# A change to a kernel

A Trainium2 kernel in raw Bass. Each change is traced through the code before it is run; then its result is given, and at the end why.

## The inputs

From the reference program:

~~~python
kernel_name = 'mk_xattn_seq_d1_seqx_r4_1eb0af'
~~~

The reference program's inputs, by name, type and shape:

~~~text
x: float32 [16, 128, 320]
ctx_768: float32 [16, 128, 192]
L0_xattn_Wq: float32 [320, 320]
L0_xattn_Wk: float32 [192, 320]
L0_xattn_Wv: float32 [192, 320]
L0_xattn_Wq_ca: float32 [4, 320]
L0_xattn_Wk_ca: float32 [192, 320]
L0_xattn_Wv_ca: float32 [192, 320]
L0_xattn_Wout: float32 [320, 320]
L0_xattn_b_out: float32 [320]
~~~

## The kernel

This version passes the check below. Parts that the changes do not touch are left out, as marked.

~~~python
from contextlib import ExitStack
import concourse.bass as bass
from concourse import mybir
F32 = mybir.dt.float32
F32R = mybir.dt.float32r
BF16 = mybir.dt.bfloat16
U32 = mybir.dt.uint32
ACT = mybir.ActivationFunctionType
ALU = mybir.AluOpType
AX = mybir.AxisListType
B, S, HID = 16, 128, 320
CAD, T = 192, 4
HEADS = 8
D = HID // HEADS
SCALE = float(D) ** -0.5
KEYS = S - T
PAIRS = B // 2
KC = 3 * D
NC = 3
PAD = KC * NC
HT = HEADS * T
XP = 128
XC = 3
CP = 2
QC = 2 * KC
KL = HID - QC
# ... lines 27 to 30 left out
Q_SLOTS, K_SLOTS = (0, 0, 1), (0, 1, 0)
STACK = 16 * 9
# ... lines 33 to 38 left out
BIAS_ROW = 96
# ... lines 40 to 46 left out
        self.j, self.a, self.b, self.kind = j, a, b, kind
        self.par = b % 2
    def lin(self, per, off=0):
        if self.a == 0:
            return per * self.b + off
        return self.j * (per * self.a) + (per * self.b + off)
    def half(self, per, off=0):
# ... lines 54 to 58 left out
class Ring:
    def __init__(self, prologue, first, mid, last, epilogue):
        self.lists = dict(prologue=prologue, first=first, mid=mid, last=last, epilogue=epilogue)
    def no(self, at, name):
        n = {k: len(v) for k, v in self.lists.items()}
        if at == "prologue":
            k = self.lists["prologue"].index(name)
            return k, k % 2
        if at == "epilogue":
            k = n["prologue"] + n["first"] + (PAIRS - 2) * n["mid"] + n["last"]
            k += self.lists["epilogue"].index(name)
            return k, k % 2
        k = self.lists[at.kind].index(name)
        if at.kind == "first":
            k += n["prologue"]
            return k, k % 2
        k += n["prologue"] + n["first"] - n["mid"]
        return at.lin(n["mid"], k), (n["mid"] * at.b + k) % 2
    def ago(self, at, name):
        if at.kind == "first":
            return self.no("prologue", name)
        mid, back = self.lists["mid"], len(self.lists["mid"]) - self.lists["mid"].index(name)
        assert mid[-back:] == self.lists["first"][-back:]
        start = len(self.lists["prologue"]) + len(self.lists["first"]) - len(mid)
        return at.lin(len(mid), start - back), (len(mid) * at.b + start - back) % 2
LATE_D = [["v2T"], ["VW0", "VW1"], ["VW2", "VW3"], ["CA1"]]
def of_a(end, front):
    return end * ["P3T"] + front * ["QM", "QT01", "MT", "XG", "V0", "V1"]
def of_d(late, end, front):
    return (end * ["hsT0"] + ["PV0"] + late * LATE_D[0] + end * ["out0"]
# ... lines 89 to 97 stand in the diff
    with ExitStack() as stack:
        def sb(name, shape, dt=F32):
            return stack.enter_context(nc.sbuf_tensor(name, shape, dt))
        def ps(name, dt=F32):
            return stack.enter_context(nc.psum_tensor(name, [128, 512], dt))
        def sem(name):
            return stack.enter_context(nc.semaphore(name))
        wq = sb("wq", [XP, XC, QW])
        probsT = wq[:].rearrange("p c n -> p (c n)")[:, 0:HEADS * S].rearrange("p (h n) -> p h n", h=HEADS)
        wqT = sb("wqT", [XP, NC, PAD])
        probs = wqT[:].rearrange("p c n -> p (c n)")[:, 0:HEADS * S].rearrange("p (h n) -> p h n", h=HEADS)
        raw_kv = sb("raw_kv", [XP, 2 * CP * HID])
        wk = raw_kv[:, 0:CP * HID].rearrange("p (c n) -> p c n", c=CP)
        wv = raw_kv[:, CP * HID:].rearrange("p (c n) -> p c n", c=CP)
        hs = raw_kv[:, 0:2 * XC * XP].rearrange("p (b n) -> p b n", b=2)
        by_head = raw_kv[:, 2 * XC * XP:2 * XC * XP + 2 * HEADS * HT] \
            .rearrange("p (b h n) -> p b h n", b=2, h=HEADS)
# ... lines 115 to 121 stand in the diff
        wk_r = sb("wk_r", [XP, 2 * CP - 1, HID], F32R)
        wv_r = sb("wv_r", [XP, 2 * CP - 1, HID], F32R)
# ... lines 124 to 130 stand in the diff
        ca_rest = sb("ca_rest", [S, B * T])
        ca_parts = sb("ca_parts", [S, 2, B * T], BF16)
        ca_stack = sb("ca_stack", [S, B, 4, 32], BF16)
        ca_rows = sb("ca_rows", [128, B, S], BF16)
        ca_now = sb("ca_now", [128, 2, 4, S], BF16)
        ca_less = sb("ca_less", [128, 4, S], BF16)
        k2_blocks = sb("k2_blocks", [KC, NC, B, 3 * T])
        v2_blocks = sb("v2_blocks", [KC, NC, B, HT])
        g_blocks = sb("g_blocks", [KC, NC, B, 3, HT])
        vw_parts = [sb(f"vw_part{i}", [128, B // 4, HID], F32R) for i in range(2)]
        vw_stack = sb("vw_stack", [128, B, HID], F32R)
        x_sb = sb("x_sb", [S, 2, 2, HID])
        x_h = sb("x_h", [KC, NC, 2 * S])
        xT = sb("xT", [XP, XC, 2 * S])
        ctxT = sb("ctxT", [XP, CP, 2 * S])
        xT_r = [sb(f"xT_r{i}", [XP, XC, 2 * S], F32R) for i in range(2)]
        ctxT_r = [sb(f"ctxT_r{i}", [XP, CP, 2 * S], F32R) for i in range(2)]
        q_parts = [sb(f"q_part{i}", [KC, NC, 2 * S], F32R) for i in range(2)]
        k_parts = [sb(f"k_part{i}", [KC, NC, 2 * KEYS], F32R) for i in range(2)]
# ... lines 150 to 155 stand in the diff
        m_parts = sb("m_parts", [S, 2, 2 * HT], BF16)
        m_stack = sb("m_stack", [S, 2, HEADS, 32], BF16)
        m_rows = sb("m_rows", [128, 2, 2, S], BF16)
        neg_max = sb("neg_max", [S, HEADS])
        max_rest = sb("max_rest", [S, HEADS])
        recip = sb("recip", [S, 2, HEADS])
        xg = sb("xg", [S, 2, HEADS, HT + 1])
        hsT_r = [sb(f"hsT_r{i}", [XP, 2, XC, S], F32R) for i in range(2)]
        scores3 = sb("scores3", [S, 2, HT])
# ... lines 165 to 168 left out
        p3 = sb("p3", [S, 2, HT])
        probs3 = sb("probs3", [S, 2, 4, HT], F32R)
        probs3T = sb("probs3T", [128, 2, S], F32R)
        scores = [ps("scores0"), ps("scores1")]
# ... lines 173 to 195 left out
        w_parts = sem("w_parts")
# ... lines 197 to 200 left out
        q_low = sem("q_low")
        k_high = sem("k_high")
        q_stacked = sem("q_stacked")
        k_stacked = sem("k_stacked")
# ... lines 205 to 219 left out
        d_drained = sem("d_drained")
        scored = sem("scored")
# ... lines 222 to 225 left out
        exped = sem("exped")
# ... lines 227 to 238 left out
        def g_out(masked, src, r):
            for c in range(NC):
                heads = 3 if c < 2 else 2
# ... lines 242 to 253 left out
        def unit(at, k):
            return at.lin(4, k)
# ... lines 256 to 264 left out
        def _(sp):
            def load_x(row, par):
                sp.dma_start(x_sb[:, par], x[bass.ds(row, 2)].rearrange("b s h -> s b h")) \
                    .then_inc(loaded_x[par], 16)
# ... lines 269 to 272 left out
            def load_ctx(pair):
                sp.dma_start(ctxT[:].rearrange("p c n -> p (c n)"),
                             ctx_cols[bass.ds(pair, 1)].rearrange("o p n -> (o p) n")) \
                    .then_inc(loaded_ctx, 16)
            def load_xh(pair):
                sp.dma_start(x_h[:].rearrange("p c n -> p (c n)"),
                             x_heads[bass.ds(pair, 1)].rearrange("o p n -> (o p) n")) \
                    .then_inc(loaded_xh, 16)
            def store(b, row):
                sp.dma_start(out[bass.ds(row, 1)].rearrange("b s h -> (b s) h"), out_sb[:, b, :]) \
                    .then_inc(out_free[b], 16)
            def stack_heads(parts, slots, stack_sb, done):
                for slot, part in enumerate(slots):
                    for j in range(3):
                        chunks = NC if j < HEADS - 6 else NC - 1
                        sp.dma_start(
                            stack_sb[D * slot:D * slot + D].bitcast(F32)[:, 3 * j:3 * j + chunks, :]
                                .rearrange("p h n -> p (h n)"),
                            parts[part][D * j:D * j + D].bitcast(F32)[:, 0:chunks, :]
                                .rearrange("p c n -> p (c n)")).then_inc(done, 16)
            load_xT(0)
            sp.dma_start(caQ[:, :], ca_picked).then_inc(loaded_ca, 16)
            load_ctx(0)
            sp.dma_start(caT[:], ca_cols).then_inc(loaded_caT, 16)
            sp.dma_start(wk_ca[:], Wk_ca).then_inc(loaded_wk_ca, 16)
            sp.dma_start(wk[:], Wk).then_inc(loaded_wk, 16)
            sp.dma_start(wv[:], Wv).then_inc(loaded_wv, 16)
            load_xh(0)
            sp.dma_start(wv_ca[:], Wv_ca).then_inc(loaded_wv_ca, 16)
# ... lines 302 to 316 stand in the diff
                return value if isinstance(value, int) else sp.snap(value)
            def body(at):
                more, ahead = at.kind != "last", at.a != 0 or at.b + 2 < PAIRS
                first = at.kind == "first"
                if not first:
                    before = [fixed(at.lin(2, b - 2)) for b in range(2)]
                    out_made = [fixed(RING_D.no(at, f"out{b}")[0] + 1) for b in range(2)]
                    if more:
# ... lines 325 to 331 stand in the diff
                    ctx_done = fixed(at.lin(CTX_SPLIT, 2 * CTX_SPLIT))
                    xg_made = fixed(RING_A.no(at, "XG")[0] + 1)
                if not first:
                    for b in range(2):
                        sp.wait_ge(d_drained, out_made[b])
                        store(b, before[b])
                    if more:
                        load_x(row, 1 - at.par)
                if more and ahead:
                    sp.wait_ge(x_split, x_done)
                    load_xT(pair)
                    sp.wait_ge(ctx_split, ctx_done)
                    load_ctx(pair)
                if more:
                    sp.wait_ge(d_drained, k_made)
                    stack_heads(k_parts, K_SLOTS, k_stack[1 - at.par], k_stacked)
                    sp.wait_ge(q_low, q_made)
                    stack_heads(q_parts, Q_SLOTS, q_stack[1 - at.par], q_stacked)
                if more and ahead:
                    sp.wait_ge(a_filled, xg_made)
                    load_xh(pair)
# ... lines 353 to 358 stand in the diff
                body(At(j, 2, 2, "mid"))
            body(At(0, 0, PAIRS - 3, "mid"))
            body(At(0, 0, PAIRS - 2, "mid"))
            body(At(0, 0, PAIRS - 1, "last"))
            for b in range(2):
                sp.wait_ge(d_drained, RING_D.no("epilogue", f"out{b}")[0] + 1)
                store(b, B - 2 + b)
            for b in range(2):
                sp.wait_ge(out_free[b], 16 * (PAIRS + 1))
        @block.gpsimd
        def _(pool):
# ... lines 370 to 380 left out
            gp.memset(zeros[:], 0.0).then_inc(zeroed, 1)
            gp.memset(xg[:, :, :, HT:HT + 1], 1.0).then_inc(made, 1)
# ... lines 383 to 385 left out
            def split(src, rest, parts, base, done):
                gp.tensor_tensor(parts[:, 0, :], src, zeros[:, 0:2 * HT], ALU.add).then_inc(done, 1)
                pool.wait_ge(done, base + 1)
                gp.tensor_tensor(rest[:, :], src, parts[:, 0, :], ALU.subtract).then_inc(done, 1)
                pool.wait_ge(done, base + 2)
                gp.tensor_tensor(parts[:, 1, :], rest[:, :], zeros[:, 0:2 * HT], ALU.add) \
                    .then_inc(done, 1)
                pool.wait_ge(done, base + 3)
# ... lines 394 to 405 left out
            def stack_m(at):
                base = at.lin(9, 9)
                pool.wait_ge(a_drained, RING_A.no(at, "MT")[0] + 1)
# ... lines 409 to 418 left out
            def low_weight(w, parts, full, n):
                pool.wait_ge(w_high, n)
                gp.tensor_tensor(parts[:, full + 1:], w[:, 0:full], parts[:, 0:full], ALU.subtract) \
                    .then_inc(w_parts, 1)
                pool.wait_ge(w_parts, 2 * n - 1)
                gp.tensor_tensor(parts[64:XP, full], w[64:XP, full], parts[64:XP, full],
                                 ALU.subtract).then_inc(w_parts, 1)
                pool.wait_ge(w_parts, 2 * n)
# ... lines 427 to 433 left out
            def body(at):
# ... lines 435 to 438 left out
                else:
                    pool.wait_ge(d_drained, RING_D.ago(at, "PV3")[0] + 1)
# ... lines 441 to 444 left out
                if at.kind == "first":
                    pool.wait_ge(d_drained, RING_D.no(at, "VW3")[0] + 1)
                    stack_values(gp, 0)
                pool.wait_ge(d_drained, RING_D.no(at, "PV2")[0] + 1)
                twice(0)
                if at.kind == "last":
                    pool.wait_ge(d_drained, RING_D.no(at, "PV3")[0] + 1)
# ... lines 452 to 454 left out
        def _(act):
            def copy(dst, src, scale=1.0):
                return nc.scalar.activation(dst, src, ACT.Copy, scale=scale)
            def piece(at, name):
                n, bank = RING_A.no(at, name)
# ... lines 460 to 462 left out
            act.dma_start(hmask[:].rearrange("p c h t -> p (c h t)"), masks_in) \
                .then_inc(loaded_own, 16)
            act.dma_start(wqT[0:KC], WqT).then_inc(loaded_wqT, 16)
            act.wait_ge(loaded_xT, 16)
            copy(xT_r[0][:], xT[:]).then_inc(x_split, 1)
            act.wait_ge(loaded_wq, 16)
            copy(wq_r[:, 0:XC], wq[:]).then_inc(wq_split, 1)
            act.wait_ge(loaded_ctx, 16)
            copy(ctxT_r[0][:], ctxT[:]).then_inc(ctx_split, 1)
            def high_weight(w, parts, full):
                copy(parts[:, 0:full + 1], w[:]).then_inc(w_high, 1)
            act.wait_ge(loaded_wk, 16)
            high_weight(wk, wk_r, CP - 1)
            def setup(r):
                act.wait_ge(loaded_own, 16)
                act.wait_ge(g_filled, r + 1)
                g_out(copy, scores[1] if r == 0 else turned[1], r) \
                    .then_inc(g0_made if r == 0 else g2_made, 1)
            def front(at, name):
                par = 0 if at == "prologue" else 1 - at.par
                src = piece(at, name)
                if name == "MT":
                    ins = copy(m[:, :].rearrange("k (b n) -> k b n", b=2),
                               src[:, 0:2 * XP].rearrange("k (b n) -> k b n", b=2)[:, :, M_ROW:])
                elif name == "XG":
# ... lines 488 to 507 stand in the diff
                    ins = copy(k_parts[0][:, 0:2, :], bank_d[bank][0:KC, 0:4 * KEYS]
                               .rearrange("p (c n) -> p c n", c=2))
                ins.then_inc(k_high, 1)
            def values(src, par, b):
                copy(v_sb[0:KEYS, par, b, :, 0:D],
                     src[0:KEYS, 0:HID].rearrange("k (h d) -> k h d", h=HEADS)).then_inc(a_drained, 1)
            def values_before(at, b):
                n, bank = RING_A.ago(at, f"V{b}")
                act.wait_ge(a_filled, n + 1)
                values(bank_a[bank], at.par, b)
            def high_x(at):
                act.wait_ge(a_filled, RING_A.ago(at, "QT01")[0] + 1)
                act.wait_ge(loaded_xT, at.lin(16, 32))
                copy(xT_r[0][:], xT[:]).then_inc(x_split, 1)
            def high_ctx(at):
                act.wait_ge(a_filled, RING_A.ago(at, "V1")[0] + 1)
                act.wait_ge(loaded_ctx, at.lin(16, 32))
                copy(ctxT_r[0][:], ctxT[:]).then_inc(ctx_split, 1)
            def high_hidden(at, b):
                if b == 0:
                    n, bank = RING_D.no(at, "hsT0")
                    act.wait_ge(d_filled, n + 1)
                    src = bank_d[bank]
                else:
                    act.wait_ge(hidden_turned, at.lin(1))
                    src = scores[1]
                copy(hsT_r[0][:, b], src[:, 0:XC * S].rearrange("p (c n) -> p c n", c=XC)) \
# ... lines 535 to 541 left out
            def exps(n, keys):
                for half in range(2):
                    act.wait_ge(maxed, n * 2 + (half + 1))
                    for h in range(4 * half, 4 * half + 4):
                        k = h % 4
                        last = nc.scalar.activation(
                            probs[:, h, 0:keys], scores[half][:, k * keys:(k + 1) * keys], ACT.Exp,
                            bias=neg_max[:, h:h + 1])
                    last.then_inc(exped, 1)
            def turned_copy(n, keys):
                for half in range(2):
                    act.wait_ge(turned_full, n * 2 + (half + 1))
                    copy(probsT[0:keys, 4 * half:4 * half + 4, :],
                         turned[half][0:keys, :].rearrange("k (h q) -> k h q", h=4)) \
# ... lines 556 to 569 stand in the diff
            def exps3(at):
                act.wait_ge(less3_made, at.lin(1, 1))
                nc.scalar.activation(exp3[:], less3[:], ACT.Exp, scale=SCALE).then_inc(exp3_made, 1)
            def copy_probs3(at):
                src = piece(at, "P3T")
                copy(probs3T[:, :, :], src[:, 0:2 * S].rearrange("p (b n) -> p b n", b=2)) \
                    .then_inc(a_drained, 1)
            def body(at):
                more, first = at.kind != "last", at.kind == "first"
                if first:
                    exps_turned(unit(at, 0))
                if more:
# ... lines 582 to 585 left out
                if more:
                    high_ctx(at)
                if first:
                    act.wait_ge(loaded_wout, 16)
                    high_weight(wout, wout_r, XC - 1)
                if not first:
                    exps_turned(unit(at, 0))
                if not first:
                    high_hidden(at, 0)
                    copy_probs3(at)
                    high_hidden(at, 1)
# ... lines 597 to 602 stand in the diff
                    front(at, "QM")
                    front(at, "QT01")
                    front(at, "MT")
                turned_copy(unit(at, 2), KEYS)
                if more:
                    exps3(at)
                exps(unit(at, 3), KEYS)
                if more:
                    front(at, "XG")
                else:
                    exps3(at)
                turned_copy(unit(at, 3), KEYS)
            pairs(act, body)
            for b in range(2):
                act.wait_ge(last_turned, b + 1)
                copy(hsT_r[0][:, b], scores[b][:, 0:XC * S].rearrange("p (c n) -> p c n", c=XC)) \
# ... lines 619 to 622 left out
        def _(dve):
            v = nc.vector
            def copy(dst, src):
                return v.tensor_copy(dst, src)
            def piece(at, name):
                n, bank = RING_D.no(at, name)
# ... lines 629 to 642 left out
            def low_x():
                dve.wait_ge(x_split, 1)
                v.tensor_tensor(xT_r[1][:], xT[:], xT_r[0][:], ALU.subtract).then_inc(x_split, XC)
# ... lines 646 to 676 left out
            def g_heads():
                dve.wait_ge(g_filled, 2)
                for c in range(NC):
                    width = T * (3 if c < 2 else 2)
                    shape = [KC, B, 3, width]
                    last = v.tensor_tensor(
# ... lines 683 to 687 left out
            def pick_first(src):
                for j in range(4):
                    rows = slice(32 * j, 32 * j + 32)
                    copy(ca_now[rows, :, j, :], src[rows].bitcast(BF16)[:, 0:2 * S]
                         .rearrange("p (b q) -> p b q", b=2))
            def pick_ca(row):
                for j in range(4):
                    rows = slice(32 * j, 32 * j + 32)
                    copy(ca_now[rows, :, j, :], ca_rows[rows, bass.ds(row, 2), :])
            def late(at, step):
                for name in LATE_D[step]:
                    src = piece(at, name)
                    if name == "v2T":
                        for c in range(NC):
                            rows = KC if c < NC - 1 else BIAS_ROW
                            ins = v.tensor_tensor(
                                v2_blocks[0:rows, c].rearrange("p b (h t) -> p b h t", h=HEADS),
                                src[0:rows, c * B * T:(c + 1) * B * T]
                                    .rearrange("p (b t) -> p b t", b=B)
                                    .unsqueeze(2).broadcast_to([rows, B, HEADS, T]),
                                hmask[0:rows, c].unsqueeze(1).broadcast_to([rows, B, HEADS, T]),
                                ALU.mult)
                    elif name == "CA1":
                        ins = ca_rows_out(src, 1)
                    else:
                        n = int(name[2])
                        copy(vw_parts[0][:, n, :], src[:, 0:HID]).then_inc(vw_high, 1)
                        dve.wait_ge(vw_high, n + 1)
                        ins = v.tensor_tensor(vw_parts[1][:, n, :], src[:, 0:HID],
                                              vw_parts[0][:, n, :], ALU.subtract)
                    ins.then_inc(d_drained, 1)
            def low_q(at, name):
                n, bank = RING_A.no(at, name)
                dve.wait_ge(a_drained, n + 1)
                c = slice(0, 2) if name == "QT01" else slice(2, 3)
                rows = KC if name == "QT01" else KL
                v.scalar_tensor_tensor(q_parts[1][0:rows, c, :],
                                       bank_a[bank][0:rows, 0:(c.stop - c.start) * 2 * S]
                                       .rearrange("p (c n) -> p c n", n=2 * S), SCALE,
                                       q_parts[0][0:rows, c, :], ALU.mult, ALU.subtract) \
# ... lines 728 to 736 stand in the diff
                                              k_parts[0][:, 0:2, :], ALU.subtract)
                    else:
                        ins = v.tensor_tensor(k_parts[1][0:KL, 2, :], src[0:KL, 0:2 * KEYS],
                                              k_parts[0][0:KL, 2, :], ALU.subtract)
                else:
                    ins = copy(m_rows[:, :, :, :],
                               src[:, 0:2 * S].bitcast(BF16)
                                   .rearrange("p (b g n) -> p b g n", b=2, g=2))
                ins.then_inc(d_drained, 1)
            def maxima(n, keys):
                for half in range(2):
                    dve.wait_ge(scored, n * 2 + (half + 1))
                    v.tensor_reduce(neg_max[:, 4 * half:4 * half + 4],
                                    scores[half][:, 0:4 * keys].rearrange("q (h k) -> q h k", h=4),
                                    AX.X, ALU.max, negate=True).then_inc(maxed, 1)
            def split_max(at, b):
# ... lines 753 to 758 left out
                copy(part[:, :, :, :, 0], whole).then_inc(max_split, 1)
# ... lines 760 to 763 left out
                copy(part[:, :, :, :, 1], rest).then_inc(max_split, 1)
# ... lines 765 to 767 left out
            def place(at, b):
                dve.wait_ge(stack_turned, at.lin(2, b + 1))
                src = scores[0].bitcast(BF16)
                for j in range(4):
                    rows = slice(32 * j, 32 * j + 32)
                    last = copy(ca_less[rows, j, :], src[rows, 0:S])
                last.then_inc(placed, 1)
            def norm(at, k):
                n = unit(at, k)
                if k < 2:
                    src = piece(at, f"PV{k}")[:, 0:HEADS * (HT + 1)] \
                        .rearrange("q (h n) -> q h n", h=HEADS)
                    v.reciprocal(recip[:, k, :], src[:, :, HT]).then_inc(inverted, 1)
                    dve.wait_ge(inverted, n + 1)
                    v.tensor_tensor(by_head[:, k], src[:, :, 0:HT],
                                    recip[:, k, :].unsqueeze(2).broadcast_to([S, HEADS, HT]),
                                    ALU.mult).then_inc(d_drained, 1)
# ... lines 785 to 788 left out
                v.tensor_tensor(hs[:, k - 2, 0:HID].rearrange("q (h d) -> q h d", h=HEADS),
                                src[:, :, 0:D],
                                recip[:, k % 2, :].unsqueeze(2).broadcast_to([S, HEADS, D]),
                                ALU.mult).then_inc(d_drained, 1)
            def over_heads(at, k):
                dve.wait_ge(d_drained, RING_D.no(at, f"PV{k}")[0] + 1)
# ... lines 795 to 804 left out
            def softmax3_end(at):
# ... lines 806 to 810 left out
                v.tensor_tensor(p3[:].rearrange("q b (h t) -> q (b h) t", t=T), exp3[:],
                                sum3[:, 1, :].unsqueeze(2).broadcast_to([S, 2 * HEADS, T]),
                                ALU.mult).then_inc(probs3_made, 1)
                dve.wait_ge(probs3_made, at.lin(3, 1))
                wide = p3[:].unsqueeze(2).broadcast_to([S, 2, 2, HT])
                copy(probs3[:, :, 0:2, :], wide).then_inc(probs3_made, 1)
# ... lines 817 to 819 left out
            def low_hidden(at, b):
                src = piece(at, "hsT0") if b == 0 else scores[1]
                dve.wait_ge(hs_high, at.lin(2, b - 1))
                v.tensor_tensor(hsT_r[1][:, b], src[:, 0:XC * S].rearrange("p (c n) -> p c n", c=XC),
                                hsT_r[0][:, b], ALU.subtract) \
                    .then_inc(d_drained if b == 0 else hidden_low, 1)
# ... lines 826 to 830 left out
            def finish(at, b, par):
# ... lines 832 to 838 left out
                v.tensor_tensor(out_sb[:, b, :], src[:, 0:HID], x_sb[:, par, b, :], ALU.add) \
                    .then_inc(d_drained, 1)
            def stack_m():
                dve.wait_ge(a_drained, RING_A.no("prologue", "MT")[0] + 1)
                copy(m_parts[:, 0, :], m[:, :]).then_inc(m_step, 1)
# ... lines 844 to 847 left out
                copy(m_parts[:, 1, :], m_rest[:, :]).then_inc(m_step, 1)
# ... lines 849 to 851 left out
                for slot, part in enumerate(M_PART):
                    dst = m_stack[:, :, :, T * slot:T * slot + T].rearrange("k b h t -> k (b h) t")
                    if part == 2:
                        v.tensor_tensor(dst, wide[2], wide[1], ALU.subtract).then_inc(m_step, 1)
                    else:
                        copy(dst, wide[part]).then_inc(m_step, 1)
            dve.wait_ge(loaded_ca, 16)
            stack_ca()
            low_wq()
# ... lines 861 to 878 stand in the diff
                if not first:
                    low_hidden(at, 0)
                split_max(at, 1)
                if more:
                    norm(at, 0)
# ... lines 884 to 886 left out
                if not more:
# ... lines 888 to 893 left out
                if more:
                    front(at, "KT2")
                maxima(unit(at, 2), KEYS)
# ... lines 897 to 900 left out
                if more:
                    norm(at, 1)
                    over_heads(at, 1)
                    front(at, "KT01")
                    softmax3_start(at)
                    low_q(at, "QM")
                    low_q(at, "QT01")
# ... lines 908 to 939 left out
        def _(pe):
            mm = nc.tensor.matmul
# ... lines 942 to 946 left out
            def fill_d(at, name):
                n, bank = RING_D.no(at, name)
                if not (isinstance(n, int) and n < 2):
                    pe.wait_ge(d_drained, n - 1)
                return bank_d[bank]
            def got_a(at, name):
                pe.wait_ge(a_drained, RING_A.no(at, name)[0] + 1)
            def got_d(at, name):
                pe.wait_ge(d_drained, RING_D.no(at, name)[0] + 1)
            def turn(dst, src, rows, eye=None):
                return nc.tensor.transpose(dst, src, (ident if eye is None else eye)[0:rows, 0:rows])
            def passes(dst, steps, stationary, moving, first=True, last=True):
                for i, (w, half, c) in enumerate(steps):
                    ins = mm(dst, stationary(w, half, c), moving(w, half, c),
                             start=first and i == 0, stop=last and i == len(steps) - 1)
                return ins
            def setup(name):
                if name == "k2T":
                    project_ca(fill_a("prologue", name), wk_ca, loaded_wk_ca).then_inc(a_filled, 1)
                    return
                r = int(name[1])
                dst = (scores[1], turned[0], turned[1])[r]
                got_a("prologue", "k2T")
                pe.wait_ge(loaded_wqT, 16)
                for c in range(NC):
                    rows, heads = (KC, 3) if c < 2 else (HID - 2 * KC, 2)
                    width = B * heads * T
                    last = mm(dst[0:KC, c * B * 3 * T:c * B * 3 * T + width],
                              wqT[0:rows, c, r * KC:(r + 1) * KC],
                              k2_blocks[0:rows, c, :, 0:heads * T], start=True, stop=True)
                last.then_inc(g_filled, 1)
# ... lines 978 to 986 left out
            def late(at, step):
                for name in LATE_D[step]:
# ... lines 989 to 991 left out
                    elif name[:2] == "VW":
                        pe.wait_ge(loaded_wh, 16)
                        pe.wait_ge(bias_made, 2)
                        got_d(at, "v2T")
                        n = int(name[2])
                        for c in range(NC):
                            rows = KC if c < NC - 1 else BIAS_ROW + 1
                            last = mm(dst[:, 0:HID],
                                      v2_blocks[0:rows, c, 4 * n:4 * n + 4, :]
                                          .rearrange("p b n -> p (b n)"),
                                      wout_heads[0:rows, c, :], start=c == 0, stop=c == NC - 1)
# ... lines 1003 to 1010 left out
            def front(at, name):
                par = 0 if at == "prologue" else 1 - at.par
                split = (lambda per: per) if at == "prologue" else (lambda per: at.lin(per, 2 * per))
                a = name in RING_A.lists["prologue"]
                dst = (fill_a if a else fill_d)(at, name)
                if name in ("QM", "QT01"):
                    if name == "QM":
                        pe.wait_ge(x_split, split(X_SPLIT))
                    for i, q in enumerate((2,) if name == "QM" else (0, 1)):
                        rows = XP if q == 2 else KC
                        last = passes(dst[0:rows, i * 2 * S:(i + 1) * 2 * S], X_PASSES,
# ... lines 1022 to 1028 stand in the diff
                        for r in range(NC):
                            heads = 3 if r < 2 else 2
                            last = mm(dst[:, (HEADS * b + 3 * r) * HT:(HEADS * b + 3 * r + heads) * HT],
                                      x_h[:, r, b * S:(b + 1) * S],
                                      g_blocks[:, r, bass.ds(row + b, 1), 0:heads, :]
                                          .rearrange("p b j n -> p (b j n)"),
# ... lines 1035 to 1041 stand in the diff
                    if name == "KT2":
                        pe.wait_ge(ctx_split, split(CTX_SPLIT))
                    for i, k in enumerate((0, 1) if name == "KT01" else (2,)):
                        rows = KL if k == 2 else KC
                        last = passes(dst[0:rows, i * 2 * KEYS:(i + 1) * 2 * KEYS], C_PASSES,
                                      lambda w, half, c: wk_r[:, w, K_CHUNKS[k]],
                                      lambda w, half, c: ctxT_r[half][:, c, :]
                                      .rearrange("p (b k) -> p b k", b=2)[:, :, 0:KEYS])
                elif name in ("V0", "V1"):
                    b = int(name[1])
                    last = passes(dst[0:KEYS, 0:HID], C_PASSES,
                                  lambda w, half, c: ctxT_r[half][:, c, b * S:b * S + KEYS],
                                  lambda w, half, c: wv_r[:, w, :])
                else:
                    pe.wait_ge(m_step, split(9))
# ... lines 1057 to 1063 left out
            def channel_scores(n, at, b):
                for half in range(2):
                    for k in range(4):
                        last = mm(scores[half][:, k * S:(k + 1) * S],
                                  ca_now[:, b, k, :], m_rows[:, b, half, :],
                                  start=True, stop=True)
                    last.then_inc(scored, 1)
            def turn_stack(at, b):
                pe.wait_ge(max_split, at.lin(8, 4 * b + 4))
                turn(scores[0].bitcast(BF16)[:, 0:S],
                     ca_stack[:, bass.ds(at.lin(2, b), 1)].rearrange("q o j n -> q (o j n)"),
                     S, ident16).then_inc(stack_turned, 1)
            def scores_turned(at, b):
                pe.wait_ge(placed, at.lin(2, b + 1))
                for half in range(2):
# ... lines 1079 to 1089 stand in the diff
                                  q_stack[at.par][:, PLACE[4 * half + k], tok],
                                  k_stack[at.par][:, PLACE[4 * half + k], keys],
                                  start=True, stop=True)
                    last.then_inc(scored, 1)
            def turn_probs(n, keys):
                for half in range(2):
                    pe.wait_ge(exped, n * 2 + (half + 1))
                    for k in range(4):
                        last = turn(turned[half][0:keys, k * S:(k + 1) * S],
                                    probs[:, 4 * half + k, 0:keys], S)
                    last.then_inc(turned_full, 1)
            def weigh(at, k):
                n, b, keys = unit(at, k), k % 2, S if k < 2 else KEYS
                dst = fill_d(at, f"PV{k}")
                for h in range(HEADS):
                    if h % 4 == 0 and k < 2:
                        pe.wait_ge(exped, n * 2 + (h // 4 + 1))
                    elif h % 4 == 0:
                        pe.wait_ge(turned_out, at.lin(4, 2 * b + (h // 4 + 1)))
                    if k < 2:
                        last = mm(dst[:, h * (HT + 1):(h + 1) * (HT + 1)], probsT[:, h, :],
                                  xg[:, b, h, :], start=True, stop=True)
                    else:
                        last = mm(dst[:, h * (D + 1):(h + 1) * (D + 1)], probsT[0:keys, h, :],
                                  v_sb[0:keys, at.par, b, h, :], start=True, stop=True)
                    if k == 3 and h == 2 and at.kind != "last":
# ... lines 1116 to 1129 left out
            def turn_last(b):
                pe.wait_ge(hs_twice, 2 * (PAIRS - 1) + b + 1)
                turn_chunks(scores[b], b).then_inc(last_turned, 1)
# ... lines 1133 to 1139 left out
            def add_probs3(at, b, dst, **group):
# ... lines 1141 to 1150 left out
                return mm(dst[:, 0:HID], probs3T[:, b, :],
                          vw_stack[:, bass.ds(seq, 1), :].rearrange("p g n -> p (g n)"), **group)
            def add_hidden(at, b, dst, first, last):
                if at == "epilogue":
                    pe.wait_ge(last_low, b + 1)
                elif b == 0:
                    got_d(at, "hsT0")
                else:
                    pe.wait_ge(hidden_low, at.lin(1))
                pe.wait_ge(w_parts, 6)
                for i, (w, half, c) in enumerate(X_PASSES):
                    ins = mm(dst[:, 0:HID], hsT_r[half][:, b, c, :], wout_r[:, w, :],
# ... lines 1163 to 1165 left out
                return ins
# ... lines 1167 to 1171 left out
            for _ in range(WARM):
                mm(scores[1][:, :], ca_now[:, 0, 0, :], ca_now[:, 0, :, :].rearrange("p j q -> p (j q)"),
                   start=True, stop=True)
            setup("k2T")
            pe.wait_ge(made, 3)
            pe.wait_ge(wq_split, 3)
            front("prologue", "QM")
# ... lines 1179 to 1202 stand in the diff
            def body(at):
                more, first = at.kind != "last", at.kind == "first"
                scores_turned(at, 0)
                channel_scores(unit(at, 1), at, 1)
                if not first:
                    turn_probs3(at)
# ... lines 1209 to 1218 left out
                if more:
                    front(at, "KT2")
# ... lines 1221 to 1227 left out
                    project(at, 1)
                weigh(at, 1)
                if more:
                    front(at, "KT01")
                    front(at, "QM")
                    front(at, "QT01")
# ... lines 1234 to 1244 stand in the diff
                    got_d(at, "MsT")
                    pe.wait_ge(exped, unit(at, 3) * 2 + 2)
                    channel_scores(unit(at, 4), at.next(), 0)
                turn_probs(unit(at, 3), KEYS)
                if more:
                    if first:
                        late(at, 3)
                    front(at, "V0")
                    front(at, "V1")
# ... lines 1254 to 1265 left out
def kernel(**inputs):
# ... lines 1267 to 1271 left out
    def by_chunks(a, chunks, rows):
        full = np.zeros((chunks * rows,) + a.shape[1:], a.dtype)
# ... lines 1274 to 1291 left out
    for h in range(HEADS):
        rows = slice(h * D, (h + 1) * D)
# ... lines 1294 to 1322 left out
~~~

## The check

Each version is built for the chip and then run in the instruction-level simulator with its race detector on. The run must end, and the outputs must be finite and agree with the reference within bounds. A version can fail by a data race, a semaphore race, a deadlock, NaN or inf, wrong values, a read of memory that it has not written, or a refusal by the build. The simulator fills memory that was never written with NaN and refuses most reads of bytes that still belong to an earlier tile.

## Change 1, to the kernel above

~~~diff
--- before.py
+++ after.py
@@ -89,9 +89,9 @@
             + front * ["KT2"] + late * LATE_D[1] + end * ["out1"] + ["PV1"]
             + front * ["KT01"] + late * LATE_D[2] + front * ["MsT"] + ["PV2"]
             + late * LATE_D[3] + ["PV3"])
-RING_A = Ring(["k2T", "QM", "QT01", "MT", "V0", "V1", "XG"],
+RING_A = Ring(["k2T", "QM", "MT", "QT01", "V0", "V1", "XG"],
               of_a(0, 1), of_a(1, 1), of_a(1, 0), ["P3T"])
-RING_D = Ring(["CA0", "KT2", "MsT", "KT01"],
+RING_D = Ring(["CA0", "MsT", "KT2", "KT01"],
               of_d(1, 0, 1), of_d(0, 1, 1), of_d(0, 1, 0), ["out0", "out1"])
 def attention(nc, x, x_cols, x_heads, ctx_cols, ca_cols, ca_picked, Wq, WqT, Wk, Wv, Wk_ca,
               Wv_ca, Wout, Wout_heads, masks_in, out):
@@ -115,7 +115,8 @@
         wout = sb("wout", [XP, XC, HID])
         out_sb = wout[:].rearrange("p c n -> p (c n)")[:, 0:2 * HID].rearrange("p (b n) -> p b n", b=2)
         started = sb("started", [XP, 2])
-        wk_ca = sb("wk_ca", [CAD // 2, 2, PAD])
+        raw_ca = sb("raw_ca", [XP, 6 * KEYS])
+        wk_ca = raw_ca[0:CAD // 2, 0:2 * PAD].rearrange("p (r n) -> p r n", r=2)
         wv_ca = sb("wv_ca", [CAD // 2, 2, PAD])
         wout_heads = sb("wout_heads", [KC, NC, HID])
         wq_r = sb("wq_r", [XP, 2 * XC - 1, QW], F32R)
@@ -124,7 +125,7 @@
         wout_r = sb("wout_r", [XP, 2 * XC - 1, HID], F32R)
         ident = sb("ident", [128, 128])
         ident16 = sb("ident16", [128, 128], BF16)
-        zeros = sb("zeros", [128, XC * 2 * S])
+        zeros = sb("zeros", [128, 2 * HT])
         hmask = sb("hmask", [KC, NC, HEADS, T])
         caT = sb("caT", [CAD // 2, 2, B * T])
         caQ = sb("caQ", [S, B * T])
@@ -150,6 +151,12 @@
         qm_last = sb("qm_last", [XP, 2 * S])
         q_stack = [sb(f"q_stack{i}", [KC, HEADS, 2 * S], F32R) for i in range(2)]
         k_stack = [sb(f"k_stack{i}", [KC, HEADS, 2 * KEYS], F32R) for i in range(2)]
+        first_q = x_sb[:].rearrange("p a b n -> p (a b n)")[:, 2 * HID:2 * HID + 4 * S] \
+            .rearrange("p (c n) -> p c n", c=2)
+        first_q2 = sb("first_q2", [KL, 2 * S])
+        k_last = sb("k_last", [KL, 2, 2, KEYS])
+        k_blocks = [t[0:KC, 0:6 * KEYS].rearrange("p (c j k) -> p c j k", c=2, j=3)
+                    for t in (wqT[:].rearrange("p c n -> p (c n)"), raw_ca[:])]
         v_sb = sb("v_sb", [S, 2, 2, HEADS, D + 1])
         m = sb("m", [S, 2 * HT])
         m_rest = sb("m_rest", [S, 2 * HT])
@@ -302,15 +309,10 @@
             sp.dma_start(wout[:], Wout).then_inc(loaded_wout, 16)
             sp.dma_start(wout_heads[:], Wout_heads).then_inc(loaded_wh, 16)
             load_x(0, 0)
-            load_x(2, 1)
             sp.wait_ge(x_split, X_SPLIT)
             load_xT(1)
             sp.wait_ge(ctx_split, CTX_SPLIT)
             load_ctx(1)
-            sp.wait_ge(q_low, 2)
-            stack_heads(q_parts, Q_SLOTS, q_stack[0], q_stacked)
-            sp.wait_ge(d_drained, RING_D.no("prologue", "KT01")[0] + 1)
-            stack_heads(k_parts, K_SLOTS, k_stack[0], k_stacked)
             sp.wait_ge(a_filled, RING_A.no("prologue", "XG")[0] + 1)
             load_xh(1)
             def fixed(value):
@@ -325,7 +327,7 @@
                         row = fixed(at.lin(2, 2))
                 if more:
                     k_made = fixed(RING_D.no(at, "KT01")[0] + 1)
-                    q_made = fixed(at.lin(2, 4))
+                    q_made = fixed(at.lin(2, 2))
                 if more and ahead:
                     pair = fixed(at.lin(1, 2))
                     x_done = fixed(at.lin(X_SPLIT, 2 * X_SPLIT))
@@ -353,6 +355,8 @@
                 if first:
                     sp.wait_ge(d_drained, RING_D.no(at, "VW3")[0] + 1)
                     stack_values(sp, 1)
+                    sp.wait_ge(scored, 8)
+                    load_x(2, 1)
             body(At(0, 0, 0, "first"))
             with sp.Fori(0, (PAIRS - 2) // 2 - 1) as j:
                 body(At(j, 2, 1, "mid"))
@@ -488,20 +492,23 @@
                     ins = copy(xg[:, :, :, 0:HT],
                                src.rearrange("k (b h n) -> k b h n", b=2, h=HEADS))
                 else:
-                    if at != "prologue":
-                        act.wait_ge(q_stacked, at.lin(STACK, STACK))
+                    early = at == "prologue"
+                    if not early and at.kind != "first":
+                        act.wait_ge(q_stacked, at.lin(STACK))
+                    high = first_q if early else q_parts[0]
+                    high_last = first_q2[:, :] if early else q_parts[0][0:KL, 2, :]
                     if name == "QT01":
-                        ins = copy(q_parts[0][:, 0:2, :],
+                        ins = copy(high[0:KC, 0:2, :],
                                    src[0:KC, :].rearrange("p (c n) -> p c n", c=2), SCALE)
                     else:
                         copy(qm_last[:, :], src[:, 0:2 * S], SCALE)
-                        ins = copy(q_parts[0][0:KL, 2, :], src[0:KL, 0:2 * S], SCALE)
+                        ins = copy(high_last, src[0:KL, 0:2 * S], SCALE)
                 ins.then_inc(a_drained, 1)
             def high_keys(at, name):
                 n, bank = RING_D.no(at, name)
                 act.wait_ge(d_filled, n + 1)
-                if at != "prologue":
-                    act.wait_ge(k_stacked, at.lin(STACK, STACK))
+                if at.kind != "first":
+                    act.wait_ge(k_stacked, at.lin(STACK))
                 if name == "KT2":
                     ins = copy(k_parts[0][0:KL, 2, :], bank_d[bank][0:KL, 0:2 * KEYS])
                 else:
@@ -556,14 +563,12 @@
                         .then_inc(turned_out, 1)
             act.wait_ge(a_drained, RING_A.no("prologue", "k2T")[0] + 1)
             front("prologue", "QM")
-            front("prologue", "QT01")
-            high_keys("prologue", "KT2")
             front("prologue", "MT")
             setup(0)
-            high_keys("prologue", "KT01")
             act.wait_ge(loaded_wv, 16)
             high_weight(wv, wv_r, CP - 1)
             setup(2)
+            front("prologue", "QT01")
             values(piece("prologue", "V0"), 0, 0)
             values(piece("prologue", "V1"), 0, 1)
             front("prologue", "XG")
@@ -597,6 +602,8 @@
                 if more:
                     high_keys(at, "KT2")
                 exps_turned(unit(at, 1))
+                if first:
+                    act.wait_ge(scored, 2 * unit(at, 2) + 2)
                 exps(unit(at, 2), KEYS)
                 if more:
                     high_keys(at, "KT01")
@@ -728,9 +735,22 @@
                     .then_inc(q_low, 1)
             def front(at, name):
                 src = piece(at, name)
-                if name in ("KT01", "KT2"):
-                    dve.wait_ge(k_high, (1 if name == "KT2" else 2) if at == "prologue"
-                                else at.lin(2, 3 if name == "KT2" else 4))
+                if at == "prologue" and name == "KT01":
+                    for j in range(3):
+                        for b in range(2):
+                            ins = v.tensor_scalar(
+                                k_blocks[b][:, :, j],
+                                src[0:KC, 0:4 * KEYS]
+                                    .rearrange("p (c b k) -> p b c k", c=2, b=2)[:, b],
+                                hmask[:, 0, j, 0:1], None, ALU.mult)
+                elif at == "prologue" and name == "KT2":
+                    for j in range(2):
+                        ins = v.tensor_scalar(
+                            k_last[:, j],
+                            src[0:KL, 0:2 * KEYS].rearrange("p (b k) -> p b k", b=2),
+                            hmask[0:KL, 0, j, 0:1], None, ALU.mult)
+                elif name in ("KT01", "KT2"):
+                    dve.wait_ge(k_high, at.lin(2, 1 if name == "KT2" else 2))
                     if name == "KT01":
                         ins = v.tensor_tensor(k_parts[1][:, 0:2, :], src[0:KC, 0:4 * KEYS]
                                               .rearrange("p (c n) -> p c n", c=2),
@@ -861,18 +881,16 @@
             low_x()
             dve.wait_ge(loaded_own, 16)
             keys_ca()
-            low_q("prologue", "QM")
             pick_first(piece("prologue", "CA0"))
             ca_rows_out(piece("prologue", "CA0"), 0).then_inc(d_drained, 1)
-            low_q("prologue", "QT01")
-            front("prologue", "KT2")
             stack_m()
             front("prologue", "MsT")
-            front("prologue", "KT01")
             g_heads()
             maxima(0, S)
             split_max(At(0, 0, 0, "first"), 0)
+            front("prologue", "KT2")
             place(At(0, 0, 0, "first"), 0)
+            front("prologue", "KT01")
             def body(at):
                 more, first = at.kind != "last", at.kind == "first"
                 maxima(unit(at, 1), S)
@@ -1022,7 +1040,8 @@
                                       lambda w, half, c: wq_r[:, w, Q_CHUNKS[q]],
                                       lambda w, half, c: xT_r[half][:, c, :])
                 elif name == "XG":
-                    pe.wait_ge(q_low, split(2))
+                    if at != "prologue":
+                        pe.wait_ge(q_low, at.lin(2, 2))
                     row = 0 if at == "prologue" else at.lin(2, 2)
                     pe.wait_ge(loaded_xh, split(16))
                     for b in range(2):
@@ -1035,7 +1054,8 @@
                                       start=True, stop=True)
                 elif name == "MT":
                     got_a(at, "QM")
-                    pe.wait_ge(q_low, 1 if at == "prologue" else at.lin(2, 3))
+                    if at != "prologue":
+                        pe.wait_ge(q_low, at.lin(2, 1))
                     for b in range(2):
                         last = turn(dst[:, b * XP:(b + 1) * XP], qm_last[:, b * S:(b + 1) * S], XP)
                 elif name in ("KT01", "KT2"):
@@ -1079,11 +1099,29 @@
                     mm(turned[half][:, :], m_rows[:, b, half, :],
                        ca_less[:, :, :].rearrange("p j q -> p (j q)"), start=True, stop=True) \
                         .then_inc(turned_full, 1)
+            def first_scores(b):
+                tok = slice(b * S, (b + 1) * S)
+                for half, runs in enumerate((((0, 0, 3), (1, 0, 1)), ((1, 1, 2), (2, 0, 2)))):
+                    col = 0
+                    for c, j, heads in runs:
+                        width, rows = heads * KEYS, KL if c == 2 else KC
+                        keys = k_last[:, :, b] if c == 2 else k_blocks[b][:, c]
+                        last = mm(scores[half][:, col:col + width], first_q2[:, tok] if c == 2 else first_q[0:rows, c, tok],
+                                  keys[:, j:j + heads],
+                                  start=True, stop=True)
+                        col += width
+                    last.then_inc(scored, 1)
             def token_scores(at, b):
+                if at.kind == "first":
+                    if b == 0:
+                        got_a("prologue", "QT01")
+                        got_d("prologue", "KT01")
+                    first_scores(b)
+                    return
                 tok, keys = slice(b * S, (b + 1) * S), slice(b * KEYS, (b + 1) * KEYS)
                 if b == 0:
-                    pe.wait_ge(q_stacked, at.lin(STACK, STACK))
-                    pe.wait_ge(k_stacked, at.lin(STACK, STACK))
+                    pe.wait_ge(q_stacked, at.lin(STACK))
+                    pe.wait_ge(k_stacked, at.lin(STACK))
                 for half in range(2):
                     for k in range(4):
                         last = mm(scores[half][:, k * KEYS:(k + 1) * KEYS],
@@ -1179,24 +1217,23 @@
             pe.wait_ge(ca_split, 4 + len(CA_PART))
             dst = fill_d("prologue", "CA0")
             turn_ca(dst, 0).then_inc(d_filled, 1)
-            front("prologue", "QT01")
             setup("G0")
-            pe.wait_ge(w_parts, 2)
-            front("prologue", "KT2")
             front("prologue", "MT")
             setup("G1")
+            setup("G2")
             pe.wait_ge(made, 6)
             front("prologue", "MsT")
-            front("prologue", "KT01")
-            setup("G2")
+            front("prologue", "QT01")
             got_d("prologue", "MsT")
             pe.wait_ge(g0_made, 1)
             channel_scores(0, At(0, 0, 0, "first"), 0)
+            pe.wait_ge(w_parts, 2)
+            front("prologue", "KT2")
             pe.wait_ge(w_parts, 4)
-            pe.wait_ge(q_low, 2)
             front("prologue", "V0")
             turn_stack(At(0, 0, 0, "first"), 0)
             front("prologue", "V1")
+            front("prologue", "KT01")
             pe.wait_ge(g1_made, 1)
             pe.wait_ge(g2_made, 1)
             front("prologue", "XG")
@@ -1234,11 +1271,10 @@
                     front(at, "MT")
                 turn_probs(unit(at, 2), KEYS)
                 token_scores(at, 1)
-                if more:
-                    front(at, "XG")
                 if first:
                     late(at, 2)
                 if more:
+                    front(at, "XG")
                     front(at, "MsT")
                 weigh(at, 2)
                 if more:
~~~

### Trace

1. The hunks in order.
- `RING_A` and `RING_D` prologue orders change: A is k2T 0, QM 1, MT 2, QT01 3, V0 4, V1 5, XG 6; D is CA0 0, MsT 1, KT2 2, KT01 3.
- `wk_ca` becomes a view of `raw_ca`. `zeros` shrinks to 64 columns.
- `first_q` (in `x_sb`), `first_q2`, `k_last` and `k_blocks` (in `wqT` and `raw_ca`) are new.
- SP drops the prologue stacking, lowers `q_made`, and defers `load_x(2, 1)` behind `scored` 8.
- ACT redirects the first q and rebases the `q_stacked` and `k_stacked` waits. Its prologue is reordered, and a `scored` wait precedes the first `exps`.
- DVE writes masked keys straight from PSUM, `k_high` is rebased, and the prologue is reordered.
- PE rebases `q_low`, adds `first_scores`, reorders the prologue and moves XG behind `late(at, 2)`.

2. Do drains follow the new rings? PE fills A as k2T, QM, MT, QT01, V0, V1, XG. ACT drains QM, MT, QT01, V0, V1, XG after k2T, in the same order. PE fills D as CA0, MsT, KT2, KT01, and DVE drains in that order. `fill_d` for KT2 waits for `d_drained` 1, and KT01 waits for 2. The body's PV0 is n=4 and waits for 3, the drain of KT2 in its bank. Ring lengths stay 7 and 4, so later numbers hold.

3. Is there a cycle in the prologue? ACT reaches `setup(2)` before QT01 and needs `g_filled` 3; PE issues G2 before QT01. MsT needs MT drained and nine m steps, which DVE makes after CA0. `channel_scores(0)` needs `g0_made`, which follows G0. DVE then runs `g_heads`, `maxima`, `split_max` and KT2. PE issues KT2 before `turn_stack`, and `place` waits for that turn. KT01 is the last D piece on both. No wait points backwards.

4. Are the wrapped shapes right? `raw_ca` is 744 columns and `wk_ca` takes 720. A `k_blocks` view is [120, 2, 3, 124], and the source slice `[:, b]` after `p b c k` is [120, 2, 124], matching `k_blocks[b][:, :, j]`. `k_last[:, j]` is [80, 2, 124], matching `(b k)`. The scalar `hmask[:, 0, j, 0:1]` is [120, 1] and follows the `loaded_own` wait. DVE reads one PSUM tensor and writes SBUF, which is legal.

5. Are the scores the right heads? Half 0 has heads 0 to 2 from chunk 0 (372 columns) and head 3 from chunk 1, ending at 496. Half 1 has heads 4 and 5 at 0:248 and heads 6 and 7 at 248:496. Chunk 0's head mask has the same 40-row blocks in every chunk if `hmask` is a head indicator, as `v2_blocks` uses it; its values are in a left-out part. `SCALE` is applied in both q copies. A second `start=True` in the bank clears bits, not data, by the Trainium skill's PSUM page, and nothing here accumulates across runs.

6. Who else touches `first_q`? It is `x_sb` columns 640:1152, the parity-1 half. `load_x(0, 0)` writes 0:640. The deferred `load_x(2, 1)` waits for `scored` 8: unit 0 makes 2, unit 1 makes 4, token unit 2 makes 6, unit 3 makes 8. All first-pair q reads precede the eighth increment on PE. The load still issues before body 1 on SP, and the total on `loaded_x[1]` is unchanged.

7. Who else touches `k_blocks`? `wqT` is read by G0, G1 and G2. DVE writes the view after KT01's `d_filled`, and PE issues KT01 after G2; the skill's TensorE page says matmuls complete in program order. `wk_ca` is read by k2T, earlier still. `probs` aliases `wqT` columns 0:1024 and so covers `k_blocks[0]`. Its first printed writer is `exps(unit 2)`, now behind `scored` 2*2+2 = 6, the end of b=0's reads. The b=1 reads use `raw_ca`, which `probs` does not touch.

8. Can context be overwritten under KT01? KT01 now follows V1 on PE, while `high_ctx` waits only for V1's `a_filled`. That looks open. ACT drains the prologue's XG before any body, however, and PE issues XG after KT01. XG's `a_filled` 7 therefore orders KT01 before `ctxT_r[0]` is rewritten.

9. Do the rebased counts agree? One stacking is 9 DMAs, so 144. In body 0 the q and k parts are written unguarded for the first time. SP then stacks after `q_low` 2 and KT01's drain. Body 1 waits for 144 before rewriting and before scoring; a middle body b waits for 144b, and body 7 for 1008 after seven stackings. `k_high` is 1 then 2 in body 0 and 2b+1, 2b+2 later. MT waits for `q_low` 2b+1 and XG for 2b+2, which cover DVE's reads of the QM and QT01 banks before reuse. In the prologue DVE reads neither bank.

10. Does moving XG block anything? A order stays QM, QT01, MT, XG, V0, V1, and D order stays KT01, VW2, VW3, MsT. ACT drains XG after `exps(3)`, whose scores PE issues earlier. SP's `load_xh` and then its `scored` 8 wait are met without anything further from SP.

11. Are scores banks free for `first_scores`? For b=0, `scores_turned(at, 1)` needs `placed` 2, after the maxima, split and placing reads. For b=1, `turn_probs` waits for both `exped` values of unit 2. The removed stacked waits protected operands, now covered by `got_a(QT01)` and `got_d(KT01)`; QM and KT2 drain earlier in each ring.

12. Space: growth per partition is 96 + 1024 + 1984 - 2816 = 288 bytes. Summing the printed tensors, with `QW` taken as 368 and about 704 bytes for the left-out small tiles, gives about 211,800 before and 212,100 after, against about 212,800. It fits narrowly, with `QW` unseen. Printed uses of `zeros` need 64 columns; any wider use is in a left-out part.

13. Weighing: the riskiest access is the `probs` write over `k_blocks[0]`, closed by `act.wait_ge(scored, 2 * unit(at, 2) + 2)`. The `ctxT_r` reuse is closed by the XG drain. The remainder is the narrow space total and the unseen lines. The forecast is a pass.

Verdict before the run: it passes the check (chance of passing: 83 in 100).

### Result

The version passed the check. It also gave the right result on a Trainium2 chip.

## Why change 1 passed

A near version failed with a data race:

~~~text
RaceCondition: Single-core race (core 0)
WRITE(wqT) without proper synchronization with prior op READ(wqT) which is PE instruction #158, but this WRITE is only synchronized with PE instructions through #157.
Prior Instruction I-1985 :  PE Matmult out=[dt.float32@scores1_set:[[512, 128], [1, 248]]] in=[dt.float32@wqT_set+496:[[1080, 120], [1, 248]], dt.float32@x_sb_set+896:[[1280, 120], [1, 128]]] start_tensor_calc=True stop_tensor_calc=True tile_size=(128, 128) tile_position=(0, 0) 
[cut]
~~~

From that version to this one:

~~~diff
--- before.py
+++ after.py
@@ -603,4 +603,6 @@
                     high_keys(at, "KT2")
                 exps_turned(unit(at, 1))
+                if first:
+                    act.wait_ge(scored, 2 * unit(at, 2) + 2)
                 exps(unit(at, 2), KEYS)
                 if more:
~~~

The delicate place is `wqT`, used under two names. `k_blocks[0]` occupies its columns 0:744, and `probs` occupies 0:1024 with 128 columns per head. `first_scores(0)` finishes half 0 and raises `scored` before half 1 has read its keys. `maxima` then releases ACT's `exps(unit(at, 2), KEYS)` half by half, so without another wait ACT may write heads 0 to 3 on half 0's increment alone.

The near version's message shows this. PE #158 writes `scores1` and reads `wqT_set+496` and `x_sb_set+896`. Column 496 is `k_blocks[0]` with c=1, j=1 (372+124), and 896 is `first_q` chunk 1 for b=0 (640+256). That is the run `(1, 1, 2)`, the first of half 1. The write was ordered only through #157. Likely it is head 3's `probs`, columns 384:508, which overlap the read from 496; the message does not print the writer.

The one difference is `act.wait_ge(scored, 2 * unit(at, 2) + 2)`, which is 6: 2 from unit 0, 2 from unit 1, 2 from unit 2. It covers all b=0 reads, and b=1 reads `raw_ca`. The rule, from the message, is that the write must be ordered after every read of those bytes, the last one included; the counts come from the code.

The trace in hindsight. The forecast was right. Step 7 decided it: it found the alias of `probs` over `k_blocks[0]` and closed it with the wait for 6. It did not say that half 0's exps can start while half 1 still reads, which is why the per-half `maxed` wait is too little. The growth of 288 bytes recounts as 96 + 1024 + 1984 - 2816. Step 12's total rested on a guessed `QW` and left-out tiles; the accepted build settles that the kernel fits. Step 5's reading of `hmask` rested on left-out contents; the correct values support it. Step 12's use of `zeros` outside the printed lines is settled by the same run.

To carry over. When a new operand shares bytes with a later output that is written half by half, check that the first write waits for the last half's read of the operand, not only for the half whose result it consumes.
